# A change to a kernel

A Trainium2 kernel in raw Bass. Each change is traced through the code before it is run; then its result is given, and at the end why.

## The inputs

From the reference program:

~~~python
kernel_name = 'mk_recurrent_d4_jaxref_r8_5c59cd'
~~~

The reference program's inputs, by name, type and shape:

~~~text
L0_attn_resid_pre: float32 [4, 512, 128]
L0_attn_W_Q: float32 [16, 128, 64]
L0_attn_b_Q: float32 [16, 64]
L0_attn_W_K: float32 [16, 128, 64]
L0_attn_b_K: float32 [16, 64]
L0_attn_W_V: float32 [16, 128, 64]
L0_attn_b_V: float32 [16, 64]
L0_attn_W_O: float32 [16, 64, 128]
L0_attn_b_O: float32 [128]
L0_attn_ln1_w: float32 [128]
L0_attn_ln1_b: float32 [128]
L0_attn_ln2_w: float32 [128]
L0_attn_ln2_b: float32 [128]
L0_ffn_Wr: float32 [128, 16]
L0_ffn_br: float32 [16]
L0_ffn_W1: float32 [16, 128, 128]
L0_ffn_b1: float32 [16, 128]
L0_ffn_g1: float32 [16, 128]
L0_ffn_be1: float32 [16, 128]
L0_ffn_W2: float32 [16, 128, 128]
L0_ffn_b2: float32 [16, 128]
L1_attn_Wq: float32 [128, 32]
L1_attn_Wk: float32 [128, 32]
L1_attn_Wvdown: float32 [128, 32]
L1_attn_Wvup: float32 [32, 128]
L1_ffn_router_w: float32 [128, 8]
L1_ffn_router_b: float32 [8]
L1_ffn_expert_w: float32 [8, 128, 128]
L1_ffn_expert_b: float32 [8, 128]
L2_attn_W_in: float32 [512, 128]
L2_attn_conv_w: float32 [256, 1, 3]
L2_attn_conv_b: float32 [256]
L2_attn_W_x: float32 [96, 256]
L2_attn_W_dt: float32 [256, 64]
L2_attn_b_dt: float32 [256]
L2_attn_A_log: float32 [256, 16]
L2_attn_D_param: float32 [256]
L2_attn_W_out: float32 [128, 256]
L2_attn_gamma: float32 [128]
L2_attn_beta: float32 [128]
L2_ffn_rw1: float32 [128, 128]
L2_ffn_rb1: float32 [128]
L2_ffn_rw2: float32 [128, 8]
L2_ffn_rb2: float32 [8]
L2_ffn_we1: float32 [8, 128, 512]
L2_ffn_be1: float32 [8, 512]
L2_ffn_we2: float32 [8, 512, 128]
L2_ffn_be2: float32 [8, 128]
L3_attn_M_init: float32 [128, 128]
L3_attn_eta_w: float32 [128]
L3_attn_eta_b: float32 [1]
L3_attn_alpha_w: float32 [128]
L3_attn_alpha_b: float32 [1]
L3_attn_gate_w: float32 [128]
L3_attn_gate_b: float32 [1]
L3_attn_vg_w1: float32 [128, 128]
L3_attn_vg_w2: float32 [128, 128]
L3_ffn_router_w: float32 [8, 128]
L3_ffn_w_fc: float32 [8, 512, 128]
L3_ffn_w_proj: float32 [8, 128, 512]
L3_ffn_shared_fc: float32 [512, 128]
L3_ffn_shared_proj: float32 [128, 512]
~~~

## The kernel

This version passes the check below. Parts that the changes do not touch are left out, as marked.

~~~python
from contextlib import ExitStack
import concourse.bass as bass
from concourse import mybir
F32 = mybir.dt.float32
F32R = mybir.dt.float32r
U32 = mybir.dt.uint32
ALU = mybir.AluOpType
ACT = mybir.ActivationFunctionType
AX = mybir.AxisListType
P = 128
D = 128
B, S = 4, 512
T = S // P
# ... lines 14 to 16 left out
def build(nc, I, out, layers=4):
    ctx = ExitStack()
    with ctx:
# ... lines 20 to 117 left out
        X = sb("X", [P, T, D])
        XN = sb("XN", [P, T, D])
        XNT = sb("XNT", [P, S])
        XIN = sb("XIN", [P, T, D])
# ... lines 122 to 127 left out
        with ExitStack() as c:
# ... lines 129 to 132 left out
            def st(src, rows, dst, cols=P):
                nonlocal n_st
                plan.append((n_st, rows, cols, dst))
                loads.append((stage[0:rows, n_st, 0:cols], src))
# ... lines 137 to 150 left out
            for name, dst in (("L0_attn_b_Q", bQ), ("L0_attn_b_K", bK), ("L0_attn_b_V", bV)):
                st(I[name].rearrange("(j s) k -> j (s k)", s=2), 8, dst[:, :])
            st(I["L0_ffn_g1"], 16, g1[:, :])
            st(I["L0_ffn_be1"], 16, be1[:, :])
            for name, dst in (("L2_attn_conv_b", convb), ("L2_attn_b_dt", bdt), ("L2_attn_D_param", Dp)):
                st(I[name].rearrange("(m p) -> m p", p=P), 2, dst[:, :])
# ... lines 157 to 166 left out
            for slot, rows, cols, dst in plan:
                jobs.append((stage[0:rows, slot:slot + 1, 0:cols], dst))
            def bank_of(n, src):
                return PS[0:src.shape[2], n % 4, 0:src.shape[0] * src.shape[1]]
# ... lines 171 to 222 left out
            with block:
                @block.sync
                def _(sp):
# ... lines 226 to 229 left out
                    for dst, src in loads:
                        sp.dma_start(dst, src).then_inc(s_small, 16)
                    sp.wait_ge(s_zero, 6)
                    for dst, src in padded:
                        sp.dma_start(dst, src).then_inc(s_pad, 16)
                    for dst, src in late:
                        sp.dma_start(dst, src).then_inc(s_late, 16)
                    sp.wait_ge(s_pad, 16 * len(padded))
                @block.scalar
                def _(act):
                    act.dma_start(XIN[:, :, :], x_t[0]).then_inc(s_x, 16)
                    act.dma_start(Aneg[:, :, :], I["L2_attn_A_log"].rearrange("(m p) n -> p m n", p=P)).then_inc(s_alog, 16)
                    for dst, src in direct:
                        act.dma_start(dst, src).then_inc(s_in, 16)
# ... lines 244 to 246 left out
                    for n in range(1, len(jobs), 2):
                        src, dst = jobs[n]
                        act.wait_ge(s_tr, n + 1)
                        nc.scalar.activation(dst, bank_of(n, src), ACT.Copy).then_inc(s_cpa, 1)
# ... lines 251 to 280 left out
                def _(v):
# ... lines 282 to 289 left out
                    for n in range(0, len(jobs), 2):
                        src, dst = jobs[n]
                        v.wait_ge(s_tr, n + 1)
                        nc.vector.tensor_copy(dst, bank_of(n, src)).then_inc(s_cpv, 1)
                    v.wait_ge(s_in, 16 * len(direct))
                    for w in (W1, b1):
                        link(nc.vector.reduce_sum(cen[:, :], w[:, :, :], AX.X))
# ... lines 297 to 302 left out
                def _(pe):
                    pe.wait_ge(s_const, 2)
                    for n, (src, dst) in enumerate(jobs):
# ... lines 306 to 309 left out
                        elif n == n_big:
                            pe.wait_ge(s_small, 16 * n_st)
                        if n >= 4:
                            pe.wait_ge((s_cpv, s_cpa)[n % 2], (n - 4) // 2 + 1)
                        rows = src.shape[0]
                        for k in range(src.shape[1]):
                            last = nc.tensor.transpose(bank_of(n, src)[:, k * rows:(k + 1) * rows], src[:, k, :],
                                                       ident[0:rows, 0:rows])
                        last.then_inc(s_tr, 1)
                    pe.wait_ge(s_in, 16 * len(direct))
                    nc.tensor.matmul(PS[:, 4, 0:D], wvdT[:, :], wup[:, :], start=True, stop=True).then_inc(s_tr, 1)
        flat = "p t d -> p (t d)"
        def norm_pool(plink, var, rs):
            plink(nc.gpsimd.tensor_scalar(rs, var, EPS, None, ALU.add))
            return nc.gpsimd.tensor_tensor(rs, rs, neg_half[:, 0:rs.shape[1]], ALU.pow)
        def norm_stats(link, src):
            for t in range(T):
                last = nc.vector.bn_stats(stats[:, t, :], src[:, t, :])
            link(last)
            for t in range(T):
                last = nc.vector.bn_aggr(mv[:, t, :], stats[:, t, :])
            return last
        def norm_apply(dst, src):
            for t in range(T):
                last = nc.vector.tensor_scalar(dst[:, t, :], src[:, t, :], mv[:, t, 0:1], rstd[:, t:t + 1],
                                               ALU.subtract, ALU.mult)
            return last
        def transpose_tiles(bank, src):
            for t in range(T):
                last = nc.tensor.transpose(PS[:, bank, t * P:(t + 1) * P], src[:, t, :], ident[:, :])
            return last
        def mm(o, l, r, start=True, stop=True):
            return nc.tensor.matmul(o, l, r, start=start, stop=stop)
        lsems = []
        scope = [ExitStack()]
        def lsem(name):
            h = scope[0].enter_context(nc.semaphore(name))
            lsems.append(h)
            return h
        def end_stage(*more):
            nums = sorted(h.num for h in (*lsems, *more))
            starts = [n for n in nums if n - 1 not in nums]
            ends = [n for n in nums if n + 1 not in nums]
            for first, last in zip(starts, ends):
                nc.all_engine_barrier(sems_to_clear=range(first, last + 1))
            lsems.clear()
            scope[0].close()
            scope[0] = ExitStack()
        def gate_logits(pe, lhs, w, E, bank):
            for t in range(T):
                last = mm(PS[:, bank, t * E:(t + 1) * E], lhs[:, t * P:(t + 1) * P], w[:, 0:E])
# ... lines 361 to 387 left out
        def logit_rows(bank, E):
            return PS[:, bank, 0:T * E].rearrange("p (t e) -> p t e", e=E)
        def shifted_logits(link, rows, bias, E):
            lg, pr = LG[:, :, 0:E], PR[:, :, 0:E]
            if bias is None:
# ... lines 393 to 395 left out
            link(nc.vector.reduce_max(rt[:, :, 0], lg, AX.X))
            return nc.vector.tensor_tensor(pr, lg, rep(rt[:, :, 0], E), ALU.subtract)
        def route_share(link, E):
            pr = PR[:, :, 0:E]
            link(nc.vector.tensor_tensor(pr, pr, OH[:, :, 0:E], ALU.mult))
            link(nc.vector.reduce_sum(rt[:, :, 3], pr, AX.X))
            link(nc.vector.reciprocal(rt[:, :, 3], rt[:, :, 3]))
            return nc.vector.tensor_tensor(WG[:, :, 0:E], pr, rep(rt[:, :, 3], E), ALU.mult)
        def route_top(link, E, k, renorm):
            pr, oh = PR[:, :, 0:E], OH[:, :, 0:E]
            link(nc.vector.reduce_sum(rt[:, :, 1], pr, AX.X))
# ... lines 407 to 412 left out
            link(nc.vector.reduce_sum(rt[:, :, 3], pr, AX.X))
# ... lines 414 to 416 left out
        def transpose_weights(bank, E):
            for t in range(T):
                last = nc.tensor.transpose(PS[0:E, bank, t * P:(t + 1) * P], WG[:, t, 0:E], ident[:, :])
            return last
        def weighted_biases(bank, E, b):
            for t in range(T):
                last = mm(PS[:, bank, t * P:(t + 1) * P], WGT[0:E, t * P:(t + 1) * P], b[0:E, :])
            return last
        def gate_and_add(link, silu_out, s_ap, to=X):
            link(nc.vector.tensor_tensor(silu_out, silu_out, s_ap, ALU.mult))
            return nc.vector.tensor_tensor(to[:, :, :], X[:, :, :], silu_out, ALU.add)
        def layer0():
            xn_ok, xt_ok, xt_sb = lsem("a0_xn"), lsem("a0_xt"), lsem("a0_xt_sb")
            var, rs = lsem("a0_var"), lsem("a0_rs")
            dv = lsem("a0_dve_steps")
            vp, vs = lsem("a0_v_products"), lsem("a0_v_stored")
            qk, qks = lsem("a0_qk_products"), lsem("a0_qk_stored")
            sc, nm, ex, ee = lsem("a0_scores"), lsem("a0_neg_max"), lsem("a0_exps"), lsem("a0_tail_exps")
            rc, pn = lsem("a0_inv_sums"), lsem("a0_probs")
            trA, trB, ptA, ptB = lsem("a0_trA"), lsem("a0_trB"), lsem("a0_ptA"), lsem("a0_ptB")
            pv, zs = lsem("a0_pv"), lsem("a0_z_stored")
            tl, tls, cts, ao = lsem("a0_tail"), lsem("a0_tail_stored"), lsem("a0_ct_stored"), lsem("a0_out")
            tz = lsem("a0_zeroed")
            OFF = [0, P, 3 * P, 6 * P]
            NG = 8 * T
            LAG = 3
            QK_AT = (0, 2)
            r = {k: lsem(f"f0_{k}") for k in ("logits", "shifted", "expd", "weights", "wT", "wT_stored", "bias")}
            hp, hb, sq, hn, ht = (lsem(f"f0_{k}") for k in ("hidden", "biased", "squares", "normed", "hiddenT"))
            gl, yp, ac, gt = (lsem(f"f0_{k}") for k in ("gelus", "outs", "added", "gate"))
            NU = 16
            with ExitStack() as c:
                X1 = sb("X1", [P, T, D], c=c)
                X1T = sb("X1T", [P, S], c=c)
                QT = sb("QT", [P, 2, S], c=c)
                KZ = sb("KZ", [P, 2, 2, S], c=c)
                V = sb("V", [P, 8, T, P], c=c)
                PR0 = sb("PR0", [P, 2, 2, 10 * P], c=c)
                PTS = sb("PTS", [P, 2, 2, S], c=c)
                NM = sb("NM", [P, NG, 2], c=c)
                L = sb("L", [P, NG, 2], c=c)
                E0 = sb("E0", [P, NG, 2], c=c)
                R = sb("R", [P, NG, 2], c=c)
                MX = R
                CC = sb("CC", [P, 3, 3, 16], c=c)
                CT = WGT[:, 0:3 * P].rearrange("p (t q) -> p t q", t=3)
                xtail = sb("xtail", [P, 4], c=c)
                xsum = sb("xsum", [P, 4], c=c)
# ... lines 465 to 477 left out
                def bank(k, i):
# ... lines 479 to 482 left out
                with nc.Block() as block:
                    @block.gpsimd
                    def _(g):
# ... lines 486 to 493 left out
                        plink(nc.gpsimd.tensor_copy(X[:, :, :], XIN[:, :, :]))
# ... lines 495 to 498 left out
                            p = PR0[:, j % 2, :, OFF[t]:OFF[t] + w]
                            nc.gpsimd.tensor_tensor(p, p, R[:, n, :].unsqueeze(2).to_broadcast([P, 2, w]),
                                                    ALU.mult).then_inc(pn, 1)
                        def unit_norm(i):
                            g.wait_ge(sq, i + 1)
                            plink(norm_pool(plink, SS[:, i, :], SS[:, i, :]))
                            if i >= 2:
                                g.wait_ge(ht, i - 1)
                            else:
                                g.wait_ge(trA, NG)
                                g.wait_ge(trB, NG)
                            nc.gpsimd.tensor_tensor(HN[:, i % 2, :, :], HB[:, i % 3, :, :],
                                                    SS[:, i, :].unsqueeze(2).to_broadcast([P, 4, P]),
                                                    ALU.mult).then_inc(hn, 1)
                        unit_norm(0)
                        unit_norm(1)
                        g.wait_ge(var, 3)
                        norm_pool(plink, mv[:, :, 1], rstd[:, :]).then_inc(rs, 1)
                        for i in range(2, NU):
                            unit_norm(i)
                    @block.tensor
                    def _(pe):
                        pe.wait_ge(xn_ok, 1)
                        transpose_tiles(0, XN).then_inc(xt_ok, 1)
                        pe.wait_ge(xt_sb, 1)
                        gate_logits(pe, XNT, Wr0, 16, 7).then_inc(r["logits"], 1)
                        pe.wait_ge(xn_ok, 2)
                        transpose_tiles(1, X1).then_inc(xt_ok, 1)
                        pe.wait_ge(xt_sb, 2)
                        for i in range(8):
                            t, half = divmod(i, 2)
                            if i >= 2:
                                pe.wait_ge(vs, i - 1)
                            mm(PS[:, 2 + i % 2, :], X1T[:, t * P:(t + 1) * P],
                               WV[:, half * 512:(half + 1) * 512]).then_inc(vp, 1)
                        pe.wait_ge(tls, 1)
                        for j in range(8):
                            last = mm(PS[:, 0, 3 * j:3 * j + 3], WV[:, j * P:(j + 1) * P], xtail[:, 0:3])
                        last.then_inc(tl, 1)
                        pe.wait_ge(tls, 3)
                        for j in range(8):
                            last = mm(PS[0:48, 1, 0:P], PTS[:, 0, 0, 48 * j:48 * j + 48], WO[:, j, :],
                                      start=j == 0, stop=j == 7)
                        last.then_inc(tl, 1)
                        def project(j, which):
                            if j or which:
                                pe.wait_ge(qks, 3 * j + which)
                            w = (WQ, WK)[which]
                            mm(PS[:, 7, :], w[:, j, :], X1T[:, :]).then_inc(qk, 1)
                        def scores(n):
# ... lines 549 to 594 left out
                        for n in range(NG + LAG):
                            if n >= LAG:
                                transposes(n - LAG)
# ... lines 598 to 603 left out
                            if n >= LAG:
                                values(n - LAG)
# ... lines 606 to 619 left out
                        for i in range(2, NU + 3):
# ... lines 621 to 623 left out
                            if 0 <= u < NU:
# ... lines 625 to 627 left out
                                for e in range(4):
                                    last = nc.tensor.transpose(bank(4, u)[:, e, :], HN[:, u % 2, e, :], ident[:, :])
# ... lines 630 to 634 left out
                            if 0 <= u:
# ... lines 636 to 639 left out
                                for e in range(4):
                                    last = mm(bank(6, u)[:, e, :], GT[:, u % 2, e, :], W2[:, 4 * g + e, :])
                                last.then_inc(yp, 1)
                    @block.scalar
                    def _(act):
                        act.wait_ge(xt_ok, 1)
                        nc.scalar.activation(XNT[:, :], PS[:, 0, :], ACT.Copy).then_inc(xt_sb, 1)
                        act.wait_ge(xt_ok, 2)
# ... lines 648 to 694 left out
                        for n in range(NG + LAG):
                            t = n % T
                            if n >= LAG and t != 0 and t != 3:
                                store_pt(n - LAG)
                            if n >= LAG - 1 and t == 3:
                                store_pt(n + 1 - LAG)
                            if n < NG:
                                exps(n)
                            if LAG - 1 <= n < NG + LAG - 1 and t == 2:
                                store_pt(n + 1 - LAG)
# ... lines 705 to 708 left out
                        for i in range(2, NU + 2):
                            if i < NU:
                                squares(i)
                            u = i - 2
                            if u >= 0:
                                g = u % 4
                                act.wait_ge(ht, u + 1)
                                if u >= 2:
                                    act.wait_ge(yp, u - 1)
                                for e in range(4):
                                    n = 4 * g + e
                                    last = nc.scalar.activation(GT[:, u % 2, e, :], bank(4, u)[:, e, :], ACT.Gelu,
                                                                bias=be1[:, n:n + 1], scale=g1[:, n:n + 1])
                                last.then_inc(gl, 1)
                        act.wait_ge(ac, NU)
                        nc.scalar.activation(GS, ACC, ACT.Silu).then_inc(gt, 1)
                    @block.vector
                    def _(v):
                        link = linker(v, dv)
                        norm_stats(link, XIN).then_inc(var, 1)
                        v.wait_ge(rs, 1)
                        v.wait_ge(x_out, 16)
                        norm_apply(XN, XIN).then_inc(xn_ok, 1)
                        v.wait_ge(xn_ok, 1)
                        norm_stats(link, XN).then_inc(var, 1)
                        v.wait_ge(rs, 2)
                        norm_apply(X1, XN).then_inc(xn_ok, 1)
                        v.wait_ge(xt_sb, 2)
                        link(nc.vector.reduce_sum(xsum[:, 0:T], X1T[:, :].rearrange("p (t q) -> p t q", t=T), AX.X))
                        link(nc.vector.tensor_copy(xtail[:, 2:3], xsum[:, 3:4]))
                        link(nc.vector.tensor_tensor(xtail[:, 1:2], xtail[:, 2:3], xsum[:, 2:3], ALU.add))
                        nc.vector.tensor_tensor(xtail[:, 0:1], xtail[:, 1:2], xsum[:, 1:2], ALU.add).then_inc(tls, 1)
                        v.wait_ge(r["logits"], 1)
                        shifted_logits(link, logit_rows(7, 16), br0, 16).then_inc(r["shifted"], 1)
                        v.wait_ge(r["expd"], 1)
                        route_top(link, 16, 2, True).then_inc(r["weights"], 1)
                        v.wait_ge(tl, 1)
                        nc.vector.tensor_copy(VT[:, :, :], PS[:, 0, 0:24].rearrange("p (j a) -> p j a", a=3)).then_inc(tls, 1)
                        v.wait_ge(tls, 2)
                        nc.vector.tensor_tensor(VTS, VT[:, :, :].unsqueeze(3).to_broadcast([P, 8, 3, 16]),
                                                headsel[:, :, :].unsqueeze(2).to_broadcast([P, 8, 3, 16]),
                                                ALU.mult).then_inc(tls, 1)
                        v.wait_ge(tl, 2)
                        v.wait_ge(tz, 4)
                        nc.vector.tensor_copy(G[0:48, :], PS[0:48, 1, 0:P]).then_inc(tls, 1)
                        def hidden_bias(i):
                            g = i % 4
                            v.wait_ge(hp, i + 1)
# ... lines 757 to 761 left out
                            nc.vector.tensor_tensor(HB[:, i % 3, :, :], bank(0, i), b1[:, 4 * g:4 * g + 4, :],
                                                    ALU.add).then_inc(hb, 1)
                        def row_max(n):
# ... lines 765 to 768 left out
                            link(nc.vector.reduce_max(MX[:, n, :], ps2(n)[:, :, 0:(t + 1) * P], AX.X))
# ... lines 770 to 795 left out
                        for n in range(NG + LAG):
                            if n >= LAG and n % T != 0:
                                store_pt(n - LAG)
# ... lines 799 to 802 left out
                            if n >= LAG - 1 and n % T == 3:
                                store_pt(n + 1 - LAG)
                            if n in (NG, NG + 1):
                                hidden_bias(n - NG)
                            if n > LAG and (n + 1 - LAG) % T == 0:
                                z_store((n + 1 - LAG) // T - 1)
# ... lines 809 to 814 left out
                        link(nc.vector.tensor_tensor(sa, PS[:, 2, :].rearrange("p (t d) -> p t d", t=T),
                                                     XN[:, :, :], ALU.add))
# ... lines 817 to 822 left out
                        link(norm_apply(X1, SA))
                        link(nc.vector.tensor_tensor(X1[:, :, :], X1[:, :, :], ln2w[:, :].unsqueeze(1).to_broadcast([P, T, D]), ALU.mult))
                        link(nc.vector.tensor_tensor(X1[:, :, :], X1[:, :, :], ln2b[:, :].unsqueeze(1).to_broadcast([P, T, D]), ALU.add))
                        link(nc.vector.tensor_tensor(sa, sa, X1[:, :, :], ALU.add))
# ... lines 827 to 830 left out
                        for i in range(3, NU + 4):
# ... lines 832 to 834 left out
                            if u >= 0:
                                t, g = divmod(u, 4)
                                v.wait_ge(yp, u + 1)
                                for e in range(4):
                                    ins = nc.vector.scalar_tensor_tensor(ACC[:, t, :], bank(6, u)[:, e, :],
# ... lines 840 to 847 left out
        def layer1():
            dv, pl = lsem("a1_dve_steps"), lsem("a1_pool_steps")
            var, rs, xn, xt, xts = (lsem(f"a1_{k}") for k in ("var", "rstd", "xn", "xT", "xT_stored"))
# ... lines 851 to 857 left out
            with ExitStack() as c:
                QK = sb("QK", [P, 2, S], c=c)
                V = sb("V1", [P, T, D], c=c)
                SC = sb("SC", [P, T, S], c=c)
                FI = sb("FI", [P, T, S], c=c)
                PB = sb("PB", [P, T, S], c=c)
                PT = sb("PT", [P, T, S], c=c)
                NM = sb("NM1", [P, T], c=c)
                MX = sb("MX1", [P, T], c=c)
                L = sb("L1", [P, T], c=c)
                R = sb("R1", [P, T], c=c)
                ACC = sb("ACC1", [P, T, D], c=c)
                GS = sb("GS1", [P, T, D], c=c)
                with nc.Block() as block:
                    @block.gpsimd
                    def _(g):
                        plink = linker(g, pl)
                        g.wait_ge(var, 1)
                        norm_pool(plink, mv[:, :, 1], rstd[:, :]).then_inc(rs, 1)
                        for t in range(T):
                            g.wait_ge(fi, t + 1)
                            nc.gpsimd.tensor_tensor(SC[:, t, :], SC[:, t, :], FI[:, t, :], ALU.add).then_inc(fd, 1)
                    @block.tensor
                    def _(pe):
                        pe.wait_ge(xn, 1)
                        transpose_tiles(0, XN).then_inc(xt, 1)
                        pe.wait_ge(xts, 1)
                        for i, w in enumerate((wqp, wkp)):
                            mm(PS[:, 1 + i, :], w[:, :], XNT[:, :]).then_inc(qk, 1)
                        gate_logits(pe, XNT, Wr1, NE, 0).then_inc(r["logits"], 1)
                        pe.wait_ge(qks, 2)
                        for t in range(T):
                            mm(PS[:, 4 + t, :], QK[:, 0, t * P:(t + 1) * P], QK[:, 1, :]).then_inc(sc, 1)
                        for t in range(T):
                            last = mm(PS[:, 3, t * P:(t + 1) * P], XNT[:, t * P:(t + 1) * P], wv1[:, :])
                        last.then_inc(vp, 1)
                        def expert(e):
                            if e == 0:
                                pe.wait_ge(s_late, 16 * n_late)
                            if e == 2:
                                pe.wait_ge(vs, 1)
                            if e >= 3:
                                pe.wait_ge(ad, e - 2)
                            for t in range(T):
                                last = mm(PS[:, 1 + e % 3, t * P:(t + 1) * P], XNT[:, t * P:(t + 1) * P], EW[:, e, :])
                            last.then_inc(yp, 1)
                        for e in range(3):
                            expert(e)
# ... lines 906 to 928 left out
                    def _(act):
                        act.wait_ge(xt, 1)
# ... lines 931 to 943 left out
                        for t in range(T):
                            act.wait_ge(nm, t + 1)
                            nc.scalar.activation(PB[:, t, :], SC[:, t, :], ACT.Exp, bias=NM[:, t:t + 1],
                                                 accum_out=L[:, t:t + 1]).then_inc(ex, 1)
                            if t == 1:
                                act.wait_ge(r["wT"], 1)
                                nc.scalar.activation(WGT[0:NE, :], PS[0:NE, 0, :], ACT.Copy).then_inc(r["wT_stored"], 1)
                        act.wait_ge(r["bias"], 1)
                        nc.scalar.activation(ACC[:, :, :].rearrange(flat), PS[:, 0, :], ACT.Copy).then_inc(r["bias"], 1)
                        for t in range(T):
                            act.wait_ge(tr, t + 1)
                            nc.scalar.activation(PT[:, t, :], PS[:, 4 + t, :], ACT.Copy).then_inc(pt, 1)
                            if t:
                                store_s(t - 1)
                        store_s(T - 1)
                        act.wait_ge(ad, NE)
                        nc.scalar.activation(GS[:, :, :], ACC[:, :, :], ACT.Silu).then_inc(gt, 1)
                    @block.vector
                    def _(v):
                        link = linker(v, dv)
                        norm_stats(link, X).then_inc(var, 1)
                        v.wait_ge(rs, 1)
                        norm_apply(XN, X).then_inc(xn, 1)
                        def expd():
                            for t in range(T):
                                v.wait_ge(sc, t + 1)
                                a = (T - 1 - t) * P
                                nc.vector.scalar_tensor_tensor(SC[:, t, :], PS[:, 4 + t, :], SCALE,
                                                               causal[:, a:a + S], ALU.mult, ALU.mult).then_inc(sm, 1)
                                v.wait_ge(sm, t + 1)
                                nc.vector.tensor_scalar(FI[:, t, :], SC[:, t, :], 0.0, NEG, ALU.is_equal,
                                                        ALU.mult).then_inc(fi, 1)
                            v.wait_ge(r["expd"], 1)
                        def row_max(t):
                            v.wait_ge(fd, t + 1)
                            link(nc.vector.reduce_max(MX[:, t:t + 1], SC[:, t, :], AX.X))
                            nc.vector.tensor_scalar(NM[:, t:t + 1], MX[:, t:t + 1], -1.0, None, ALU.mult).then_inc(nm, 1)
                        v.wait_ge(r["logits"], 1)
                        shifted_logits(link, logit_rows(0, NE), br1, NE).then_inc(r["shifted"], 1)
                        expd()
                        row_max(0)
                        row_max(1)
                        route_top(link, NE, 1, False).then_inc(r["weights"], 1)
                        row_max(2)
                        row_max(3)
# ... lines 989 to 1003 left out
        def layer2():
            dv, pl, ac = lsem("a2_dve_steps"), lsem("a2_pool_steps"), lsem("a2_act_steps")
            var, rs, xn, xt, xts = (lsem(f"a2_{k}") for k in ("var", "rstd", "xn", "xT", "xT_stored"))
# ... lines 1007 to 1017 left out
            with ExitStack() as c:
# ... lines 1019 to 1025 left out
                ACC = XIN
# ... lines 1027 to 1036 left out
                with nc.Block() as block:
                    @block.gpsimd
                    def _(g):
                        plink = linker(g, pl)
                        nc.gpsimd.memset(XP[:, :, :], 0.0).then_inc(zr, 1)
                        g.wait_ge(var, 1)
                        norm_pool(plink, mv[:, :, 1], rstd[:, :]).then_inc(rs, 1)
                        g.wait_ge(r["logits"], 1)
                        for m in range(2):
                            g.wait_ge(xs, m + 1)
                            nc.gpsimd.tensor_tensor(Y[m], XM[:, m, :], Dp[:, m:m + 1].to_broadcast([P, S]),
                                                    ALU.mult).then_inc(ya, 1)
                        for n in range(NS):
                            for m in range(2):
                                g.wait_ge(hc, 2 * n + m + 1)
                                g.wait_ge(ya, 2 * n + m + 1)
                                nc.gpsimd.tensor_tensor(Y[m], Y[m], H[:, n % 2, m, :], ALU.add).then_inc(ya, 1)
                        g.wait_ge(gt, 1)
                        nc.gpsimd.tensor_tensor(GG, GS, gamma[:, :].unsqueeze(1).to_broadcast([P, T, D]),
                                                ALU.mult).then_inc(gt, 1)
                        g.wait_ge(var, 2)
                        norm_pool(plink, mv[:, :, 1], rstd[:, :]).then_inc(rs, 1)
                    @block.tensor
                    def _(pe):
                        pe.wait_ge(xn, 1)
                        transpose_tiles(7, XN).then_inc(xt, 1)
                        pe.wait_ge(xts, 1)
                        for m in range(4):
                            mm(PS[:, m, :], WinT[:, m, :], XNT[:, :]).then_inc(xz, 1)
                        mm(PS[:, 6, :], rw1[:, :], XNT[:, :]).then_inc(r1, 1)
                        def hidden(n):
                            e, k = divmod(n, 4)
                            if n >= 4:
                                pe.wait_ge(hs, n - 3)
                            elif n < 2:
                                pe.wait_ge(zg, n + 1)
                            mm(PS[:, 2 + n % 4, :], we1[:, e, k * P:(k + 1) * P], XNT[:, :]).then_inc(hp, 1)
                        def outs(n):
                            u, t = divmod(n, 4)
                            if t == 0:
                                pe.wait_ge(hs, 4 * u + 4)
                                if u >= 2:
                                    pe.wait_ge(ad, u - 1)
                            for k in range(4):
                                last = mm(PS[:, 6 + u % 2, t * P:(t + 1) * P], HH[:, u % 2, k, t * P:(t + 1) * P],
                                          we2[:, u, k, :], start=k == 0, stop=k == 3)
                            if t == 3:
                                last.then_inc(yp, 1)
                        def rows(n, k, done):
# ... lines 1086 to 1089 left out
                            last.then_inc(done, 1)
# ... lines 1091 to 1137 left out
                    def _(act):
                        alink = linker(act, ac)
                        act.wait_ge(xt, 1)
# ... lines 1141 to 1186 left out
                                                     scale=Aneg[:, m, n:n + 1]).then_inc(ex, 1)
                        act.wait_ge(dtx, 1)
                        decays(0)
                        decays(1)
                        for n in range(0, NS, 2):
                            if n + 2 < NS:
                                decays(n + 2)
                                decays(n + 3)
                            if n == 0:
                                for k in range(5, 4 * LEAD):
                                    hidden(k)
                            if 2 * n + 4 * LEAD < 4 * NE:
                                for k in range(4):
                                    hidden(2 * n + 4 * LEAD + k)
                        act.wait_ge(ad, NE)
                        act.wait_ge(yg, 1)
                        nc.scalar.activation(GS, ACC[:, :, :], ACT.Silu).then_inc(gt, 1)
                    @block.vector
                    def _(v):
                        link = linker(v, dv)
                        norm_stats(link, X).then_inc(var, 1)
                        v.wait_ge(rs, 1)
                        norm_apply(XN, X).then_inc(xn, 1)
                        for m in range(2):
                            v.wait_ge(xm, m + 1)
                            o = H[:, 0, m, :]
                            link(nc.vector.tensor_scalar(o, XP[:, m, 0:S], convw[:, m, 0:1], None, ALU.mult))
                            link(nc.vector.scalar_tensor_tensor(o, XP[:, m, 1:S + 1], convw[:, m, 1:2], o, ALU.mult, ALU.add))
                            nc.vector.scalar_tensor_tensor(o, XP[:, m, 2:S + 2], convw[:, m, 2:3], o, ALU.mult,
                                                           ALU.add).then_inc(cv, 1)
                        v.wait_ge(r["logits"], 1)
                        shifted_logits(link, logit_rows(7, NE), rb2, NE).then_inc(r["shifted"], 1)
                        best(link, LG[:, :, 0:NE], NE, 2)
                        v.wait_ge(dbs, 1)
                        link(nc.vector.tensor_copy(BCR[:, 0, :], DBC))
                        nc.vector.tensor_tensor(BCR[:, 1, :], DBC, BCR[:, 0, :].bitcast(F32), ALU.subtract).then_inc(bcr, 1)
                        v.wait_ge(dte, 1)
                        link(nc.vector.tensor_scalar(DTX[:, :, :], E, 1.0, -1.0, ALU.add, ALU.add))
                        link(nc.vector.tensor_tensor(DTX[:, :, :], E, DTX[:, :, :], ALU.subtract))
                        v.wait_ge(r["expd"], 1)
                        route_share(link, NE).then_inc(r["weights"], 1)
                        v.wait_ge(dta, 2)
                        link(nc.vector.tensor_tensor(DT[:, :, :], DT[:, :, :], DTX[:, :, :], ALU.add))
                        v.wait_ge(dtl, 1)
                        nc.vector.tensor_tensor(DT[:, :, :], DT[:, :, :], LN, ALU.add).then_inc(dtx, 1)
# ... lines 1232 to 1237 left out
                        nc.vector.tensor_tensor(ACC[:, :, :].rearrange(flat), PS[:, 6, :], XN[:, :, :].rearrange(flat),
# ... lines 1239 to 1277 left out
                        link(nc.vector.tensor_tensor(sa, PS[:, 0, :].rearrange("p (t d) -> p t d", t=T), XN[:, :, :], ALU.add))
                        norm_stats(link, SA).then_inc(var, 1)
                        link(nc.vector.tensor_tensor(GB, GB, X[:, :, :], ALU.add))
# ... lines 1281 to 1286 left out
                        for t in range(T):
                            last = nc.vector.scalar_tensor_tensor(X[:, t, :], SA[:, t, :], rstd[:, t:t + 1], GB[:, t, :],
                                                                  ALU.mult, ALU.add)
                        link(last)
        def layer3(b):
            dv, pl = lsem("a3_dve_steps"), lsem("a3_pool_steps")
            var, rs, xn, xt, xts = (lsem(f"a3_{k}") for k in ("var", "rstd", "xn", "xT", "xT_stored"))
# ... lines 1294 to 1296 left out
            done, x_in = lsem("a3_output"), lsem("a3_next_input")
            gsum, xk = lsem("a3_gate_sums"), lsem("a3_chunks_laid")
            ready, op, ot, h1, hs, vt, dg, eb, nq, nn, nrm, srt = (lsem(f"a3_{k}") for k in (
                "ready", "outs", "outs_stored", "hidden", "silus", "targets", "diag", "err_rows", "squares",
# ... lines 1301 to 1307 left out
            with ExitStack() as c:
# ... lines 1309 to 1350 left out
                with nc.Block() as block:
                    @block.sync
                    def _(sp):
                        sp.dma_start(XIN[:, :, :], x_t[bass.ds((b + 1) % B, 1)].rearrange("a p t d -> (a p) t d"))\
                            .then_inc(x_in, 16)
                        sp.wait_ge(x_in, 16)
                        sp.wait_ge(done, 1)
                        sp.dma_start(out_t[bass.ds(b, 1)].rearrange("a p t d -> (a p) t d"), XN[:, :, :])\
                            .then_inc(x_out, 16)
                    @block.gpsimd
                    def _(g):
                        plink = linker(g, pl)
                        g.wait_ge(var, 1)
                        norm_pool(plink, mv[:, :, 1], rstd[:, :]).then_inc(rs, 1)
                        g.wait_ge(ns, T)
                        nc.gpsimd.tensor_tensor(NSQ[:, :], NSQ[:, :], half_pow[:, 0:T], ALU.pow).then_inc(ns, 1)
                        nc.gpsimd.tensor_copy(N[:, :], M0T[:, :]).then_inc(xk, 1)
                        g.wait_ge(xts, 1)
                        nc.gpsimd.tensor_copy(XK[:, :, 0:CH], XNT[:, :].rearrange("p (k c) -> p k c", c=CH)).then_inc(xk, 1)
                        nc.gpsimd.memset(ACC[:, :, :], 0.0).then_inc(xk, 1)
                        nc.gpsimd.memset(WG[:, :, NE - 1:NE], 1.0).then_inc(xk, 1)
                        for k in range(NC - 1):
                            g.wait_ge(nrm, k + 1)
                            nc.gpsimd.tensor_tensor(NR[:, k:k + 1], NR[:, k:k + 1], half_pow[:, 0:1], ALU.pow).then_inc(srt, 1)
                    @block.tensor
                    def _(pe):
                        pe.wait_ge(xn, 1)
                        transpose_tiles(0, XN).then_inc(xt, 1)
                        pe.wait_ge(xts, 1)
                        gate_logits(pe, XNT, WrT3, 10, 7).then_inc(r["logits"], 1)
                        def hidden(n):
                            e, k = divmod(n, 4)
                            if n >= 4:
                                pe.wait_ge(rl, n - 3)
                            mm(PS[:, n % 4, :], fcT[:, e, k * P:(k + 1) * P], XNT[:, :]).then_inc(hp, 1)
                        def outs(n):
                            u, t = divmod(n, 4)
                            if t == 0:
                                pe.wait_ge(sqs, 4 * u + 4)
                                if u >= 2:
                                    pe.wait_ge(ad, u - 1)
                            for q in range(4):
                                last = mm(PS[:, 4 + u % 2, t * P:(t + 1) * P], HH[:, u % 2, q, t * P:(t + 1) * P],
                                          pjT[:, u, q, :], start=q == 0, stop=q == 3)
                            if t == 3:
                                last.then_inc(yp, 1)
                        def final(t):
                            pe.wait_ge(rl, 4 * NE - 3)
                            pe.wait_ge(hs, 2 * t + 2)
                            mm(PS[:, 0, t * P:(t + 1) * P], HS[:, t * P:(t + 1) * P], vg2T[:, :], start=True, stop=False)
# ... lines 1401 to 1407 left out
                        for t in range(T):
                            last = mm(PS[:, 6, 2 * t:2 * t + 2], XN[:, t, :], KR[:, t, :])
# ... lines 1410 to 1421 left out
                        for k in range(NC):
                            last_chunk = k == NC - 1
                            pe.wait_ge(ready, k + 1)
# ... lines 1425 to 1448 left out
                    def _(act):
                        act.wait_ge(xt, 1)
                        nc.scalar.activation(XNT[:, :], PS[:, 0, :], ACT.Copy).then_inc(xts, 1)
                        for t in range(T):
                            nc.scalar.activation(SQJ[:, t, :], XN[:, t, :], ACT.Square,
# ... lines 1454 to 1476 left out
                            act.wait_ge(op, k + 1)
                            nc.scalar.activation(OT[:, k * CH:(k + 1) * CH], PS[:, 7, 0:CH], ACT.Copy,
                                                 accum_out=OS[:, k:k + 1]).then_inc(ot, 1)
                            relus(fill[k][0])
                            act.wait_ge(h1, k + 1)
                            nc.scalar.activation(HS[:, k * CH:(k + 1) * CH], PS[:, 6, 0:CH], ACT.Silu,
                                                 accum_out=HA[:, k:k + 1]).then_inc(hs, 1)
                            for items in fill[k][1:4]:
                                relus(items)
                            if k < NC - 1:
                                act.wait_ge(nn, k + 1)
                                nc.scalar.activation(NR[:, k:k + 1], PS[:, 6, 0:1], ACT.Copy).then_inc(nrm, 1)
                            relus(fill[k][4])
                        act.wait_ge(fo, T)
                        nc.scalar.activation(SA[:, :, :].rearrange(flat), PS[:, 0, :], ACT.Copy).then_inc(fos, 1)
                        act.wait_ge(ad, NE)
                        nc.scalar.activation(GS[:, :, :], ACC[:, :, :], ACT.Silu).then_inc(gt, 1)
                    @block.vector
                    def _(v):
                        link = linker(v, dv)
                        norm_stats(link, X).then_inc(var, 1)
                        v.wait_ge(rs, 1)
                        norm_apply(XN, X).then_inc(xn, 1)
                        def hidden(n):
                            e, k = divmod(n, 4)
                            v.wait_ge(rl, n + 1)
                            if e >= 2 and k == 0:
                                v.wait_ge(yp, e - 1)
                            nc.vector.tensor_tensor(HH[:, e % 2, k, :], RL[:, n % 3, :], RL[:, n % 3, :],
                                                    ALU.mult).then_inc(sqs, 1)
                        def outs(n):
                            u, t = divmod(n, 4)
                            if t < 3:
                                return
                            v.wait_ge(yp, u + 1)
                            if u:
                                v.wait_ge(ad, u)
                            for t in range(T):
                                last = nc.vector.scalar_tensor_tensor(ACC[:, t, :], PS[:, 4 + u % 2, t * P:(t + 1) * P],
                                                                      WG[:, t, u:u + 1], ACC[:, t, :], ALU.mult, ALU.add)
                            last.then_inc(ad, 1)
                        kinds = {"hidden": hidden, "outs": outs, "final": lambda t: None}
                        rows = PS[:, 7, 0:10 * T].rearrange("p (t e) -> p t e", e=10)
                        v.wait_ge(r["logits"], 1)
# ... lines 1521 to 1552 left out
                        nc.vector.tensor_tensor(KB[:, :], KB[:, :], KM[:, :], ALU.mult).then_inc(ready, 1)
# ... lines 1554 to 1556 left out
                        v.wait_ge(ready, 1)
# ... lines 1558 to 1562 left out
                        for k in range(NC):
# ... lines 1564 to 1585 left out
                            if not last_chunk:
# ... lines 1587 to 1590 left out
                                nc.vector.tensor_scalar(N[:, :], N2[:, :], nr, 30.0, ALU.mult, ALU.mult).then_inc(ready, 1)
                                v.wait_ge(ready, k + 2)
# ... lines 1593 to 1596 left out
                        gate_and_add(link, GS[:, :, :], SA[:, :, :], XN).then_inc(done, 1)
# ... lines 1598 to 1625 left out
~~~

## The check

Each version is built for the chip and then run in the instruction-level simulator with its race detector on. The run must end, and the outputs must be finite and agree with the reference within bounds. A version can fail by a data race, a semaphore race, a deadlock, NaN or inf, wrong values, a read of memory that it has not written, or a refusal by the build. The simulator fills memory that was never written with NaN and refuses most reads of bytes that still belong to an earlier tile. The race detector takes semaphore waits and drains, with what follows from them, as order. Queue order serves between TensorE's matmuls and transposes, except in the row-tile case below; on another engine it does not order a compute instruction's write after an earlier compute instruction's read, whatever the distance. It also counts as data races, when nothing orders them, two engines on one PSUM bank and 32-partition quadrant, reads included; two matmuls from different row tiles of one tiling mode into one bank and quadrant; and two Pool instructions in which different Q7 cores both read or both write the same 16 partitions, the cores being counted from each operand's start partition. A wait on an engine's compute instruction covers its earlier compute instructions. Most reads of SBUF or PSUM bytes last written under another tensor's name are refused, padding included.

## Change 1, to the kernel above

~~~diff
--- before.py
+++ after.py
@@ -439,7 +439,7 @@
             tz = lsem("a0_zeroed")
             OFF = [0, P, 3 * P, 6 * P]
             NG = 8 * T
-            LAG = 3
+            LAG = 4
             QK_AT = (0, 2)
             r = {k: lsem(f"f0_{k}") for k in ("logits", "shifted", "expd", "weights", "wT", "wT_stored", "bias")}
             hp, hb, sq, hn, ht = (lsem(f"f0_{k}") for k in ("hidden", "biased", "squares", "normed", "hiddenT"))
~~~

### Trace

1. The diff has one hunk: in `layer0`, `LAG` goes from 3 to 4. It alters the trip count `range(NG + LAG)` on PE, ACT and DVE, the indices passed to `transposes`, `values`, `store_pt` and `z_store`, and the guards around them. Semaphores involved are `trA`, `trB`, `ptA`, `ptB`, `pn`, `pv` and `zs`; buffers include `PR0`, `PTS` and the PSUM banks of transposes and values. No shape changes.

2. PE. `NG = 8 * T` = 32, so the loop runs n = 0..35. `if n >= LAG: transposes(n - LAG)` gives n=4→0, n=20→16, n=35→31. `values(n - LAG)` covers the same 0..31. PE therefore produces exactly 32 units, each once. This matches Pool's `g.wait_ge(trA, NG)` and `g.wait_ge(trB, NG)`, which expect 32 in each semaphore.

3. `PR0[:, j % 2, ...]` holds two groups of four units. Does one more trip of lag overrun it? Unit n reuses the place of unit n-8, while PE is at unit n-4 in trip n. The distance still fits two groups. The wait in `exps` is left out, but by these indices the old reader comes first in the intended order.

4. ACT's stores have hard-coded residues, so the cover is checked. First with LAG 3: t in {1,2} gives n-3, so 5→2 and 6→3; t=3 gives n-2, so 3→1 and 7→5; the later t=2 line gives 2→0 and 6→4. The last trip is n=34 (t=2): it stores 31, and `n < NG + LAG - 1` (34<34) blocks unit 32. The cover is exactly 0..31.

5. ACT with LAG 4. t in {1,2} gives n-4: 5→1, 6→2, 9→5, 10→6. `if n >= LAG - 1 and t == 3: store_pt(n + 1 - LAG)` gives 3→0, 7→4, 11→8. The t=2 line gives 6→3, 10→7. The sequence 0,1,2,3,4,5,6,7,8 is still increasing with no gap, so the residues alone do no harm in the middle.

6. ACT's end with LAG 4. n=33 stores 29. n=34 stores 30, then `34 < 35` lets it store 31. n=35 has t = 35 % 4 = 3, and the t=3 line has no upper bound: it calls `store_pt(32)`. With LAG 3 the loop ended at n=34, so this residue was never reached past the end. Unit 32 does not exist.

7. DVE with LAG 4. `if n >= LAG and n % T != 0` gives 5→1, 6→2, 7→3; `if n >= LAG - 1 and n % T == 3` gives 3→0, 7→4. The middle cover is again complete. At n=35 the first line stores 31 and the second calls `store_pt(32)` too. Both engines thus ask for a 33rd unit.

8. Does anything feed unit 32? PE's last call is `transposes(31)` at n=35. The bodies of both `store_pt` and of `transposes` are left out; the call pattern and the names `trA`/`trB` imply a wait for the 33rd transpose. If a `trA` or `trB` wait of 33 is issued, no printed increment meets it, since the count closes at NG.

9. `z_store`: `n > LAG and (n + 1 - LAG) % T == 0` gives n=7→0 and n=35→7, so the eight groups are covered. On DVE at n=35, however, `store_pt(32)` stands before `z_store(7)`. A stalled DVE never stores the last group, and ACT stalls before its `for i in range(2, NU + 2)` loop; its `gl` increments never come, so PE's expert phase cannot finish either.

10. Could a cycle come earlier? ACT at n=3 now stores unit 0, transposed in PE trip 4; before, it stored unit 1, also in PE trip 4. n=5 uses trip 5 in both, and the second store of n=6 uses trip 7 in both. The position of each ACT store relative to PE's trips is unchanged, so no earlier stall is shown.

11. A build refusal would need `store_pt(32)` to index a 32-long axis such as `R[:, n, :]`; its likely operand `PTS` is selected modulo 2, which does not overflow. The certain finding is the surplus call on both engines in the last trip, with no producer. Forecast: ACT and DVE wait for a 33rd transpose that PE never issues, on every schedule.

Verdict before the run: it deadlocks (chance of passing: 4 in 100).

### Result

The version deadlocked.

~~~text
DeadlockException: Deadlock detected!
simulate(): machine quiescent with 9 timeline(s) still parked — deadlock:
  Core 0: PE waits for DVE, DVE waits for PE.
  The program has branches, so an instruction said to be still to come may never run.
  Core 0: PE is stuck at I-1325 (EventSemaphore, just before kernel.py:342): a0_z_stored (Sem136) is 7 and must be >= 8. DVE I-2261 (TensorScalarPtr, kernel.py:783) adds 1 on each pass of its loop, and DVE is stuck in that loop at I-2667; 7 more instructions would add to it.
  Core 0: DVE is stuck at I-2667 (EventSemaphore, just before kernel.py:780): a0_trB (Sem132) is 32 and must be >= 33. PE I-719 (Matmult, kernel.py:575) adds 1 on each pass of its loop, and PE is stuck in that loop at I-1325; 31 more instructions would add to it.
  Core 0: PL is stuck at I-545 (TensorScalarPtr, kernel.py:323): a0_var (Sem118) is 2 and must be >= 3. DVE I-2076 (BNStatsAggregate, kernel.py:330) adds 1 on each pass of its loop, and DVE is stuck in that loop at I-2667; 2 more instructions would add to it.
  Core 0: SP is stuck at I-2920 (EventSemaphore): barrier_Pool_Activation_PE_DVE_SP_release (Sem97) is 0 and must be >= 1. PL I-2923 (EventSemaphore, just before kernel.py:354) would add 4, but comes 61 instructions after I-545, where PL is stuck; 9 more instructions would add to it.
  Core 0: 
~~~

## Trying a fix

Steps 6 to 8 found it: DVE's `a0_trB` is 32 and needs 33, the surplus `store_pt(32)`. PE (`a0_z_stored` 7 of 8) and Pool (`a0_var` 2 of 3) wait on DVE. The message is cut before any ACT entry. Both unbounded `store_pt(n + 1 - LAG)` guards need an upper bound.

~~~diff
--- before.py
+++ after.py
@@ -697,5 +697,5 @@
                             if n >= LAG and t != 0 and t != 3:
                                 store_pt(n - LAG)
-                            if n >= LAG - 1 and t == 3:
+                            if LAG - 1 <= n < NG + LAG - 1 and t == 3:
                                 store_pt(n + 1 - LAG)
                             if n < NG:
@@ -801,5 +801,5 @@
                             if n < NG:
                                 row_max(n)
-                            if n >= LAG - 1 and n % T == 3:
+                            if LAG - 1 <= n < NG + LAG - 1 and n % T == 3:
                                 store_pt(n + 1 - LAG)
                             if n in (NG, NG + 1):
~~~

With `LAG = 4` the bound is n < 35, so both calls stop at unit 28 and the other guards still cover units up to 31. DVE then reaches `z_store(7)`, which supplies the eighth `a0_z_stored`. The stall came after all middle trips, so those hold no deadlock. The risk is the tail: left-out lines tied to the loop's end may assume three trips past `NG`, or share a buffer with units still draining. Chance of passing: 77 in 100.

The patched version passed the check.

The run passed, which confirms that the surplus call was the whole fault and that the left-out tail of layer 0 accepts one more trip; the patched version was not run on a chip. The patch cures the fault: it adds no wait, keeps `LAG = 4` and drops only a store of a unit that does not exist. The two hunks ran together, so the run does not prove either alone, and of the two engines that make the surplus call, the message as printed shows only DVE stuck.

## Why change 1 failed

A consumer loop may ask only for units that its producer makes. The producer's count closes at `NG`, so a guard that runs ahead of the plain index by one needs its own upper bound wherever the loop's last trip has the residue that it tests; the residue-2 line on ACT already has one. Before the change, only the residue of the last trip protected the two lines for residue 3.

A chip would be harmed too (not run): the wait has no producer, and the Trainium skill lists an unsatisfiable set of semaphore waits among the causes of hangs.

The trace in hindsight. The forecast of a deadlock was right, and the message bears out the wait that it named on DVE. Steps 6 and 7 decided it, and they hold: the guards for residue 3 run past the end on both engines. Step 9's order on DVE, `store_pt(32)` before `z_store(7)`, is borne out by the run.

Step 8 rested on the left-out body of `store_pt` and kept its "if"; the message supplies the wait. ACT's stall in step 9 is not in the message as printed. Step 3 leaned on unseen waits in `exps`, and step 10 on unseen bodies; the patched version passed with the lag of four, so neither hid a second fault. Step 11's modulo-2 places were partly a guess, and the run settles that the build accepted the failing version.

To carry over. When a software-pipeline lag changes, run the last trip of every engine's loop and compare each consumer's highest unit with the producer's, especially where guards test a fixed residue of the trip number and have no upper bound.
